# A change to a kernel

A Trainium2 kernel in raw Bass. Each change is traced through the code before it is run; then its result is given, and at the end why.

## The inputs

From the reference program:

~~~python
kernel_name = 'mk_xattn_ffn_d2_seqx_r8_7dc8a7'
~~~

The reference program's inputs, by name, type and shape:

~~~text
x: float32 [4, 256, 256]
itok_BxS_13_99985: int32 [4, 256]
ctx_2048: float32 [4, 256, 256]
itok_BxS_0_1023: int32 [4, 256]
L0_ffn_router_w: float32 [16, 256]
L0_ffn_w_gate: float32 [16, 256, 176]
L0_ffn_w_up: float32 [16, 256, 176]
L0_ffn_w_down: float32 [16, 176, 256]
L0_ffn_sh_gate: float32 [256, 704]
L0_ffn_sh_up: float32 [256, 704]
L0_ffn_sh_down: float32 [704, 256]
L0_ffn_sh_gate_w: float32 [256, 1]
L1_xattn_W_kvc: float32 [256, 64]
L1_xattn_W_dq: float32 [256, 96]
L1_xattn_W_uq: float32 [96, 2048]
L1_xattn_W_qr: float32 [96, 1024]
L1_xattn_W_uk: float32 [64, 2048]
L1_xattn_W_kr: float32 [64, 64]
L1_xattn_W_uv: float32 [64, 2048]
L1_xattn_W_o: float32 [2048, 256]
L1_ffn_w_gate: float32 [1024, 256]
L1_ffn_w_up: float32 [1024, 256]
L1_ffn_w_down: float32 [256, 1024]
~~~

## The kernel

This version passes the check below. Parts that the changes do not touch are left out, as marked.

~~~python
from contextlib import ExitStack
import numpy as np
import concourse.bass as bass
from concourse import mybir
F32 = mybir.dt.float32
F32R = mybir.dt.float32r
BF16 = mybir.dt.bfloat16
I32 = mybir.dt.int32
U32 = mybir.dt.uint32
ALU = mybir.AluOpType
ACT = mybir.ActivationFunctionType
AX_X = mybir.AxisListType.X
P = 128
BANK = 512
B, S, D = 4, 256, 256
N = B * S
NT = N // P
TB = S // P
KD = D // P
HALF = N // 2
NE0 = B
PER_EXPERT = 12500 // NE0
E, TOPK = 16, 4
I_MOE, I_SH = 176, 704
C_SH = -(-I_SH // P)
C_MOE = E * I_MOE // P
NCH = C_SH + C_MOE
GRP = 16
NGRP = C_MOE * P // GRP
H, HD, R, KVC, QC = 16, 128, 64, 64, 96
NPAIR = H // 2
LOOKBACK = 8
NEG = -1e30
SM_SCALE = float(np.float32(1.0) / np.sqrt(np.float32(HD + R)))
FI = 1024
NF = FI // P
QB = 128.0
EPS = 1e-5
ROUND = 12582912.0
K_ID = 0
K_ONE = K_ID + P
K_COS = K_ONE + P
K_SIN = K_COS + 2 * S
K_KEY = K_SIN + S
K_HAD = K_KEY + S
K_IOTA = K_HAD + P
K_MHALF = K_IOTA + E
K_RND = K_MHALF + NT
K_END = K_RND + 2
def odd(a):
    return bin(a).count("1") % 2 == 1
def build(nc, x_d, tok_d, seg_d, ctxT_d, router_d, gu_d, dn_d, kvc_d, dq_d, uq_d, uk_d, uv_d, qr_d, qrs_d,
          kr_d, wo_d, bit_d, const_d, out_d):
    comb_scr = nc.dram_tensor("comb_scratch", (E, I_MOE // GRP, N), F32, kind="Internal").ap()
    ctx = ExitStack()
    with ctx:
        def sb(name, shape, dt=F32, scope=ctx):
            return scope.enter_context(nc.sbuf_tensor(name, shape, dt))
        def sem(name):
            return ctx.enter_context(nc.semaphore(name))
        bank = [ctx.enter_context(nc.psum_tensor(f"bank{i}", [P, BANK], F32)) for i in range(8)]
        X = sb("X", [P, NT, D])
        const = sb("const", [P, K_END])
        ident = const[:, K_ID:K_ID + P]
        ones = const[:, K_ONE:K_ONE + P]
        cos2 = const[:, K_COS:K_COS + 2 * S]
        sin1 = const[:, K_SIN:K_SIN + S]
        keyix = const[:, K_KEY:K_KEY + S]
# ... lines 69 to 75 stand in the diff
        seg = sb("seg", [P, NT], I32)
        segf = sb("segf", [P, 2, NT])
        ge = sb("ge", [P, 3, NT])
        pick = sb("pick", [P, NE0, NT])
        stats = sb("stats", [P, NT, 6])
        mv = sb("mv", [P, 4, NT, 2])
        vare = sb("vare", [P, 4, NT])
        rstd = sb("rstd", [P, 4, NT])
        hn = sb("hn", [P, 2, D])
        dq_hi = sb("dq_hi", [P, KD, QC], F32R)
        dq_lo = sb("dq_lo", [P, KD, QC], F32R)
        rw = sb("rw", [P, KD, E + P])
        rw_hi = sb("rw_hi", [P, KD, E + P], F32R)
        rw_lo = sb("rw_lo", [P, KD, E + P], F32R)
# ... lines 90 to 107 left out
        m.update(place(2048,
                       {"ctxT": ([P, KD, N], F32)},
# ... lines 110 to 127 left out
        wo, bits, ctxT, bias, H_hi, H_lo, xr, K_hi, K_lo, V_hi, V_lo = [m[k] for k in (
            "wo bits ctxT bias H_hi H_lo xr K_hi K_lo V_hi V_lo").split()]
        aq_hi, aq_lo, bq_hi, bq_lo, vo_hi, vo_lo = [m[k] for k in "aq_hi aq_lo bq_hi bq_lo vo_hi vo_lo".split()]
# ... lines 131 to 149 left out
        with last:
# ... lines 151 to 160 left out
            F = sb("F", [P, 2, FI], F32, last)
# ... lines 162 to 171 left out
        with first:
            ctx_hi = sb("ctx_hi", [P, KD, N], F32R, first)
            ctx_lo = sb("ctx_lo", [P, KD, N], F32R, first)
# ... lines 175 to 187 left out
            with one:
# ... lines 189 to 191 left out
                asel = sb("asel", [P, 2, D], F32, one)
# ... lines 193 to 201 left out
        with moe:
# ... lines 203 to 215 left out
            logit = sb("logit", [P, NT, E], F32, moe)
            rmax = sb("rmax", [P, NT], F32, moe)
            prob = sb("prob", [P, NT, E], F32, moe)
            rsum = sb("rsum", [P, NT], F32, moe)
            top8 = sb("top8", [P, NT, 8], F32, moe)
            topix = sb("topix", [P, NT, 8], U32, moe)
            onehot = sb("onehot", [P, NT, TOPK, E], F32, moe)
            comb = sb("comb", [P, NT, E], F32, moe)
            combT = sb("combT", [E, N], F32, moe)
        xin = [sem(f"xin{i}") for i in range(2)]
        ctxin = [sem(f"ctxin{i}") for i in range(KD)]
        wq_in = [sem(f"win{i}") for i in range(4)]
        guin = [sem(f"guin{i}") for i in range(2)]
        dnin = [sem(f"dnin{i}") for i in range(2)]
# ... lines 230 to 238 stand in the diff
         gate_p, up_p, gs_a, gu_v, hid_v, hh_a, hl_v, down_p, x2_v, bsm_v, btot_g, bsc_v, bt_a, bc_v, bits_a,
         sf_v, bias_v) = [sem(n) for n in (
             "lg_v z_p sg_a sg_v rsh_v rex_a cmb_v cbt_p cbt_v cbw gh_a gl_g dh_a dl_g "
             "gate_p up_p gs_a gu_v hid_v hh_a hl_v down_p x2_v bsm_v btot_g bsc_v bt_a bc_v bits_a "
             "sf_v bias_v").split()]
        (ht3_p, ht3_a, ht3_v, qc_p, qc_a, qc_v, ab_p, rot_v, qm_v, qa_g, qh_a, ql_g, s_p, sm_v, nm_v, ex_a, rc_v,
         pn_g, pn_a, pt_p, ph_a, pl_v, o_p, oh_a, ol_v, y_p, x3_v) = [sem(n) for n in (
             "ht3_p ht3_a ht3_v qc_p qc_a qc_v ab_p rot_v qm_v qa_g qh_a ql_g s_p sm_v nm_v ex_a rc_v "
             "pn_g pn_a pt_p ph_a pl_v o_p oh_a ol_v y_p x3_v").split()]
        (had_a, hads_a, xa_v, xi_v, xs_v, xr_v, xt_p, xq_a, dg_v, db_p, db_a, bg_p, bu_p, bt_v, bs_a, bh_v, bhh_a,
         bhl_g, f_p, f1_a, ff_v, fm_v, fsc_v, fr_a, fc_v, ft_p, ft_a, fo_p, x4_v, outd) = [sem(n) for n in (
             "had_a hads_a xa_v xi_v xs_v xr_v xt_p xq_a dg_v db_p db_a bg_p bu_p bt_v bs_a bh_v bhh_a "
             "bhl_g f_p f1_a ff_v fm_v fsc_v fr_a fc_v ft_p ft_a fo_p x4_v outd").split()]
# ... lines 252 to 279 left out
            return 6 if t < TB else t % 2
        def prep_bank(u):
            return 2 + (u % 2 if u < EARLY else u % 4)
        def last_prep(u):
            return max((w for w in range(u) if prep_bank(w) == prep_bank(u)), default=None)
        def split3(eng, out, w_hi, w_lo, m_hi, m_lo, first, last, **kw):
            eng.matmul(out, w_hi, m_hi, start=first, stop=False, **kw)
            eng.matmul(out, w_hi, m_lo, start=False, stop=False, **kw)
            return eng.matmul(out, w_lo, m_hi, start=False, stop=last, **kw)
        @block.sync
# ... lines 290 to 297 stand in the diff
            sp.dma_start(dq[:, :, :], dq_d).then_inc(wq_in[0], 16)
            sp.dma_start(uq[:, :, :], uq_d).then_inc(wq_in[1], 16)
            sp.dma_start(uk[:, :, :], uk_d).then_inc(wq_in[1], 16)
            sp.dma_start(qr[:, :, :], qr_d).then_inc(wq_in[2], 16)
            sp.dma_start(qrs[:, :, :], qrs_d).then_inc(wq_in[2], 16)
            sp.dma_start(uv[:, :, :], uv_d).then_inc(wq_in[3], 16)
            sp.dma_start(wo[:, :, :], wo_d).then_inc(wq_in[3], 16)
            def load_gu(c):
                if c >= 2:
                    sp.wait_ge(gh_a, c - 1)
                    sp.wait_ge(gl_g, c - 1)
                sp.dma_start(gu_raw[:, c % 2, :], gu_d[c]).then_inc(guin[c % 2], 16)
            def load_dn(c):
                if c >= 2:
                    sp.wait_ge(dh_a, c - 1)
                    sp.wait_ge(dl_g, c - 1)
                sp.dma_start(dn_raw[:, c % 2, :], dn_d[c]).then_inc(dnin[c % 2], 16)
            def load_comb(r):
                if r == 0:
                    sp.wait_ge(cbw, 16)
                if r >= 2:
                    sp.wait_ge(hid_v, 2 * (C_SH + r - 1))
                src = comb_scr.rearrange("e g n -> (e g) n")[r * (P // GRP):(r + 1) * (P // GRP), :]
                sp.dma_start(combB[:, r % 2, :], src.unsqueeze(1).to_broadcast([P // GRP, GRP, N])
                             ).then_inc(cbin[r % 2], 16)
            def load_bits(i):
                if i == 0:
                    sp.wait_ge(pfree_v, NPREP)
                else:
                    sp.wait_ge(bt_a, i)
                sp.dma_start(bw[:, :], bit_d[i]).then_inc(bwin[i], 16)
# ... lines 329 to 333 left out
            for c in range(NCH):
# ... lines 335 to 337 left out
                if c == 3:
                    sp.wait_ge(cbt_v, 2)
                    sp.dma_start(comb_scr, combT[:, :].unsqueeze(1).to_broadcast([E, I_MOE // GRP, N])
                                 ).then_inc(cbw, 16)
                    load_comb(0)
                    load_comb(1)
                if c >= C_SH and 2 + c - C_SH < C_MOE:
                    load_comb(2 + c - C_SH)
                if c in (8, 12):
                    load_bits(c // 4 - 1)
            for t in range(NT):
                sp.wait_ge(x4_v, t + 1)
                sp.dma_start(out_d[t * P:(t + 1) * P, :], X[:, t, :]).then_inc(outd, 16)
            sp.wait_ge(outd, 16 * NT)
        @block.gpsimd
# ... lines 353 to 371 stand in the diff
                    lo(kvc_lo[:, :, :], kvc[:, :, :], kvc_hi[:, :, :])
                    lo(kr_lo[:, :, :], kr[:, :, :], kr_hi[:, :, :])
                    lo(dq_lo[:, :, :], dq[:, :, :], dq_hi[:, :, :]).then_inc(wsp_g, 1)
                if t == 2:
                    pool.wait_ge(wsp_a, 2)
                    lo(aq_lo[:, :, R:3 * R], qr[:, :, :], aq_hi[:, :, R:3 * R])
                if t == 3:
                    lo(bq_lo[:, :, :], qrs[:, :, :], bq_hi[:, :, :]).then_inc(wsp_g, 1)
            for z in range(4):
                u = PREP.index(("K", z // 2, z % 2, 1))
                pool.wait_ge(pfree_v, u + 1)
                pool.tensor_tensor(kA[:, z % 2, :], kA[:, z % 2, :], kB[:, z % 2, :], ALU.add).then_inc(kk_g, 1)
# ... lines 384 to 389 left out
                pool.tensor_tensor(dn_lo[:, c % 2, :], dn_raw[:, c % 2, :], dn_hi[:, c % 2, :].bitcast(F32),
                                   ALU.subtract).then_inc(dl_g, 1)
            lo_gu(0)
            for c in range(NCH):
                if c + 1 < NCH:
                    lo_gu(c + 1)
                lo_dn(c)
                if c in (6, 10, 14):
                    i = (c - 6) // 4
                    pool.wait_ge(bsm_v, i + 1)
# ... lines 400 to 406 stand in the diff
            def share01(i):
                r = i % 2
                pool.wait_ge(rc_v, 2 * i + 1)
                if i >= 1:
                    pool.wait_ge(ql_g, i)
                pool.tensor_tensor(pr[:, r, 0:2, :], pr[:, r, 0:2, :],
                                   srec[:, r, 0:2].unsqueeze(2).to_broadcast([P, 2, S]), ALU.mult).then_inc(pn_g, 1)
            def q_add(i):
                r = i % 2
                pool.wait_ge(rot_v, i + 1)
# ... lines 417 to 421 left out
                pool.tensor_tensor(Q[R:P, r, 0:S], Q[R:P, r, 0:S], rot[R:P, r, :], ALU.add).then_inc(qa_g, 1)
                pool.wait_ge(qa_g, 2 * i + 1)
                pool.tensor_tensor(Q[0:R, r, S:2 * S], Q[0:R, r, S:2 * S], rot[0:R, r, :], ALU.add
# ... lines 425 to 428 left out
                pool.tensor_tensor(Q_lo[:, i % 2, :], Q[:, i % 2, :], Q_hi[:, i % 2, :].bitcast(F32), ALU.subtract
                                   ).then_inc(ql_g, 1)
            for i in range(SLOTS):
                if 0 <= i - 1 < PAIRS:
                    q_lo(i - 1)
                if 0 <= i - 3 < PAIRS:
                    share01(i - 3)
                if i < PAIRS:
                    q_add(i)
                if side(i + 1, "turn") is not None:
# ... lines 439 to 445 stand in the diff
                n, c = divmod(v, NF)
                pool.tensor_tensor(hp_lo[n][:, c, :], hp[:, v % 2, :], hp_hi[n][:, c, :].bitcast(F32), ALU.subtract
# ... lines 448 to 456 stand in the diff
                act.wait_ge(ctxin[k], 16)
                copy(ctx_hi[:, k, :], ctxT[:, k, :]).then_inc(cx_a, 1)
            act.wait_ge(rin, 16)
            copy(rw_hi[:, :, :], rw[:, :, :]).then_inc(rw_a, 1)
            def hi1(t):
                act.wait_ge(hT_p, t + 1)
                if t >= 2:
                    act.wait_ge(mm1_p, 2 * (t - 1))
                copy(hT_hi[:, t % 2, :, :], bank[0][:, 0:D].rearrange("p (k q) -> p k q", k=KD)
                     ).then_inc(hT_a, 1)
            def silu1(t):
                act.wait_ge(sel_v, NE0 * (t + 1))
                if t >= 2:
                    act.wait_ge(gpr_v, t - 1)
                act.activation(asil[:, t % 2, :], asel[:, t % 2, :], ACT.Silu).then_inc(sil_a, 1)
            def hi2(t):
                act.wait_ge(gT_p, t + 1)
                if t >= 2:
                    act.wait_ge(mm2_p, 2 * (t - 1))
# ... lines 476 to 491 left out
            def prepare(u):
# ... lines 493 to 506 left out
                if unit[0] == "M":
                    src = b[0:QC, :].rearrange("p (j s c) -> p j s c", s=2, c=KVC)
                    js = slice(4 * unit[1], 4 * unit[1] + 4)
                    copy(aq_hi[:, js, 0:R], src[:, :, 0, :])
                    copy(aq_hi[:, js, 3 * R:4 * R], src[:, :, 1, :]).then_inc(pevac_a, 1)
                if unit[0] == "VO":
                    copy(vo_hi[:, 2 * unit[1]:2 * unit[1] + 2, :], b[:, :].rearrange("p (j d) -> p j d", j=2)
                         ).then_inc(pevac_a, 1)
            for i in range(-1, NT + 5):
                if 0 <= i - 1 < NT:
                    hi2(i - 1)
                if 0 <= i + 1 < NT:
                    hi1(i + 1)
                if 0 <= i < NT:
                    silu1(i)
                if 0 <= i - 4 < NT:
                    hi_h(i - 4, ht2_p, ht2_a, bank[6])
                if i in (3, 4):
                    split_weights(i - 3)
                if 0 <= i - NT - 1 < EARLY:
                    prepare(i - NT - 1)
            for u in range(EARLY, NPREP):
                prepare(u)
            def hi_gu(c):
                act.wait_ge(guin[c % 2], 16 * (c // 2 + 1))
                if c >= 2:
                    act.wait_ge(up_p, 2 * (c - 1))
                copy(gu_hi[:, c % 2, :], gu_raw[:, c % 2, :]).then_inc(gh_a, 1)
            def hi_dn(c):
                act.wait_ge(dnin[c % 2], 16 * (c // 2 + 1))
                if c >= 2:
                    act.wait_ge(down_p, 2 * (c - 1))
                copy(dn_hi[:, c % 2, :], dn_raw[:, c % 2, :]).then_inc(dh_a, 1)
            act.wait_ge(pfree_v, NPREP)
            hi_gu(0)
# ... lines 542 to 628 left out
            for i in range(SLOTS):
                if side(i - 1, "turn") is not None:
                    hi_h(side(i - 1, "turn"), ht3_p, ht3_a, bank[1][:, S:2 * S])
                if side(i - 1, "queries") is not None:
# ... lines 633 to 690 left out
        def _(pe):
# ... lines 692 to 707 left out
            def product1(t, b0, w_hi, w_lo, ready, free, done):
                pe.wait_ge(ready, t + 1)
                for z in range(2):
                    if t >= 1:
                        pe.wait_ge(free, NE0 * (t - 1) + 2 * z + 2)
                    cols = slice(z * BANK, (z + 1) * BANK)
                    for k in range(KD):
                        out = bank[b0 + z][:, :]
                        pe.matmul(out, w_hi[:, t % 2, k, :], ctx_hi[:, k, cols], start=(k == 0), stop=False)
                        pe.matmul(out, w_hi[:, t % 2, k, :], ctx_lo[:, k, cols], start=False, stop=False)
                        e = pe.matmul(out, w_lo[:, t % 2, k, :], ctx_hi[:, k, cols], start=False, stop=(k == KD - 1))
                    e.then_inc(done, 1)
            def turn3(t, ready, free, done, bk):
# ... lines 721 to 725 left out
                e.then_inc(done, 1)
            def route(t):
                pe.wait_ge(ht2_v, t + 1)
                for k in range(KD):
                    tile = slice(t * P, (t + 1) * P)
                    e = split3(pe, bank[7][:, t * E:(t + 1) * E], H_hi[:, k, tile], H_lo[:, k, tile],
                               rw_hi[:, k, 0:E], rw_lo[:, k, 0:E], k == 0, k == KD - 1)
                e.then_inc(rt_p, 1)
            def prepare(u):
                unit, b = PREP[u], bank[prep_bank(u)]
                if last_prep(u) is not None:
                    pe.wait_ge(pfree_v, last_prep(u) + 1)
                if unit[0] == "kvT":
                    pe.wait_ge(sel_v, NE0 * NT)
                    pe.wait_ge(wsp_g, 1)
                    cols = slice(unit[1] * HALF, (unit[1] + 1) * HALF)
                    for k in range(KD):
                        e = split3(pe, b[:, :], kvc_hi[:, k, :], kvc_lo[:, k, :], ctx_hi[:, k, cols],
                                   ctx_lo[:, k, cols], k == 0, k == KD - 1)
                elif unit[0] == "K":
                    _, eo, n, ab = unit
                    pe.wait_ge(x1_v, NE0 * NT)
# ... lines 748 to 755 left out
                                         ident[0:KVC, 0:KVC])
                elif unit[0] == "M":
                    pe.wait_ge(wq_in[1], 32)
                    for x in range(8):
                        h = 8 * unit[1] + x
                        e = pe.matmul(b[0:QC, x * KVC:(x + 1) * KVC], uq[:, h, :], uk[:, h, :], start=True, stop=True)
                else:
                    pe.wait_ge(wq_in[3], 32)
                    for x in range(4):
                        h = 4 * unit[1] + x
# ... lines 766 to 772 stand in the diff
                    pe.wait_ge(cx_v, 1)
                    pe.wait_ge(cx_g, 1)
                if 0 <= i < NT:
                    product1(i, 2, hT_hi, hT_lo, hT_v, sel_v, mm1_p)
                if 0 <= i - 1 < NT:
                    turn2(i - 1)
                if 0 <= i + 1 < NT:
                    turn1(i + 1)
                if 0 <= i - 2 < NT:
                    product1(i - 2, 4, gT_hi, gT_lo, gT_v, x1_v, mm2_p)
                if 0 <= i - 4 < NT:
                    turn3(i - 4, hn2_v, ht2_v, ht2_p, bank[6])
                if i - 5 == 0:
                    pe.wait_ge(rw_v, 1)
# ... lines 787 to 792 left out
            def shared_gate(n):
                for k in range(KD):
                    cols = slice(n * HALF, (n + 1) * HALF)
                    e = split3(pe, bank[4 + n][:, :], rw_hi[:, k, E:E + P], rw_lo[:, k, E:E + P], H_hi[:, k, cols],
# ... lines 797 to 821 left out
            def turn_comb(v):
# ... lines 823 to 825 left out
                for t in range(NT):
                    e = turn(bank[2 * (v % 2) + t // 4][0:E, (t % 4) * P:(t % 4 + 1) * P], comb[:, t, :])
# ... lines 828 to 830 left out
            pe.wait_ge(ht2_v, NT)
# ... lines 832 to 855 left out
            def queries(i):
# ... lines 857 to 868 left out
                if side(i - 1, "turn") is not None:
                    pe.wait_ge(ht3_v, side(i - 1, "turn") + 1)
                if side(i - 1, "queries") is not None:
# ... lines 872 to 932 left out
            for i in range(SLOTS):
# ... lines 934 to 945 left out
                if side(i, "turn") is not None:
                    pe.wait_ge(rot_v, i + 1)
                    turn3(side(i, "turn"), hn3_v, ht3_v, ht3_p, bank[1][:, S:2 * S])
                if side(i, "queries") is not None:
# ... lines 950 to 953 left out
            def products(v):
# ... lines 955 to 958 left out
                for g in range(2):
                    if before is not None:
# ... lines 961 to 1018 left out
        def _(dve):
            links = [0]
            def link(ins):
                links[0] += 1
                ins.then_inc(ch_v, 1)
                dve.wait_ge(ch_v, links[0])
            def lo(out, in_, hi):
                return dve.tensor_tensor(out, in_, hi.bitcast(F32), ALU.subtract)
            def copy(out, in_):
                return dve.tensor_copy(out, in_)
            def moments(l, t):
                link(dve.bn_stats(stats[:, t, :], X[:, t, :]))
                link(dve.bn_aggr(mv[:, l, t, :], stats[:, t, :]))
            def normal(out, l, t):
                return dve.tensor_scalar(out, X[:, t, :], mv[:, l, t, 0:1], rstd[:, l, t:t + 1], ALU.subtract,
                                         ALU.mult)
            dve.wait_ge(xin[0], 16)
            moments(0, 0)
            dve.tensor_scalar(vare[:, 0, 0:1], mv[:, 0, 0, 1:2], EPS, None, ALU.add).then_inc(ln_v, 1)
            dve.wait_ge(tin, 32)
            for e_ in range(3):
                link(dve.tensor_scalar(ge[:, e_, :], tok[:, :], float((e_ + 1) * PER_EXPERT), None, ALU.is_ge))
            dve.tensor_scalar(pick[:, 0, :], ge[:, 0, :], -1.0, 1.0, ALU.mult, ALU.add)
            dve.tensor_tensor(pick[:, 1, :], ge[:, 0, :], ge[:, 1, :], ALU.subtract)
            dve.tensor_tensor(pick[:, 2, :], ge[:, 1, :], ge[:, 2, :], ALU.subtract)
# ... lines 1044 to 1055 stand in the diff
            def lo1(t):
# ... lines 1057 to 1076 stand in the diff
                dve.tensor_tensor(gpr[:, t % 2, :], asil[:, t % 2, :], asel[:, t % 2, :], ALU.mult
                                  ).then_inc(gpr_v, 1)
            def lo2(t):
# ... lines 1080 to 1091 stand in the diff
            def lo_h(t, ta, tv, bk):
                dve.wait_ge(ta, t + 1)
                tile = slice(t * P, (t + 1) * P)
                lo(H_lo[:, :, tile], bk[:, 0:D].rearrange("p (k q) -> p k q", k=KD),
                   H_hi[:, :, tile]).then_inc(tv, 1)
            def prepare(u):
                unit, b = PREP[u], bank[prep_bank(u)]
                if unit[0] == "K":
                    _, eo, n, ab = unit
                    dve.wait_ge(pps_p, u + 1)
                    if ab == 0:
# ... lines 1103 to 1110 left out
                    dve.tensor_tensor(dst[:, n, :].rearrange("p (b s) -> p b s", b=2),
                                      b[:, :].rearrange("p (b s) -> p b s", b=2),
                                      table.unsqueeze(1).to_broadcast([P, 2, S]), ALU.mult).then_inc(pfree_v, 1)
                    return
                dve.wait_ge(pevac_a, NCOPIED[u])
                if unit[0] == "kvT":
                    cols = slice(unit[1] * HALF, (unit[1] + 1) * HALF)
                    link(lo(kvT_lo[:, cols], b[0:KVC, :], kvT_hi[:, cols]))
                    dve.engine_nop().then_inc(kvT_v, 1)
                if unit[0] == "M":
                    src = b[0:QC, :].rearrange("p (j s c) -> p j s c", s=2, c=KVC)
                    js = slice(4 * unit[1], 4 * unit[1] + 4)
                    lo(aq_lo[:, js, 0:R], src[:, :, 0, :], aq_hi[:, js, 0:R])
                    link(lo(aq_lo[:, js, 3 * R:4 * R], src[:, :, 1, :], aq_hi[:, js, 3 * R:4 * R]))
                if unit[0] == "VO":
                    js = slice(2 * unit[1], 2 * unit[1] + 2)
                    link(lo(vo_lo[:, js, :], b[:, :].rearrange("p (j d) -> p j d", j=2), vo_hi[:, js, :]))
                dve.engine_nop().then_inc(pfree_v, 1)
            def key_lo(eo, n):
                dve.wait_ge(kh_a, 2 * eo + n + 1)
                dve.wait_ge(kk_g, 2 * eo + n + 1)
# ... lines 1132 to 1156 stand in the diff
                    dve.wait_ge(rw_a, 1)
                    lo(rw_lo[:, :, :], rw[:, :, :], rw_hi[:, :, :]).then_inc(rw_v, 1)
                if 0 <= i - NT - 1 < EARLY:
                    prepare(i - NT - 1)
            for u in range(EARLY, NPREP):
                if PREP[u][0] == "K" and PREP[u][3] == 0 and PREP[u][1]:
                    key_lo(0, PREP[u][2])
                prepare(u)
                if PREP[u][0] == "VO" and PREP[u][1] < 2:
                    key_lo(1, PREP[u][1])
            dve.wait_ge(rt_p, NT)
            copy(logit[:, :, :], bank[7][:, 0:NT * E].rearrange("p (t e) -> p t e", t=NT)).then_inc(lg_v, 1)
            dve.wait_ge(lg_v, 1)
            link(dve.tensor_reduce(rmax[:, :], logit[:, :, :], AX_X, ALU.max))
            dve.tensor_tensor(prob[:, :, :], logit[:, :, :], rmax[:, :].unsqueeze(2).to_broadcast([P, NT, E]),
                              ALU.subtract).then_inc(rsh_v, 1)
            def routing():
                dve.wait_ge(rex_a, 1)
                link(dve.tensor_reduce(rsum[:, :], prob[:, :, :], AX_X, ALU.add))
                link(dve.reciprocal(rsum[:, :], rsum[:, :]))
                link(dve.tensor_tensor(prob[:, :, :], prob[:, :, :], rsum[:, :].unsqueeze(2).to_broadcast([P, NT, E]),
                                       ALU.mult))
                for t in range(NT):
                    ins = dve.max(top8[:, t, :], prob[:, t, :])
                link(ins)
                for t in range(NT):
                    ins = dve.max_index(topix[:, t, :], top8[:, t, :], prob[:, t, :])
                link(ins)
                link(dve.tensor_tensor(onehot[:, :, :, :], iota,
                                       topix[:, :, 0:TOPK].unsqueeze(3).to_broadcast([P, NT, TOPK, E]), ALU.is_equal))
                link(dve.tensor_reduce(comb[:, :, :], onehot[:, :, :, :].rearrange("p t k e -> p t e k"), AX_X,
                                       ALU.add))
                link(dve.tensor_tensor(comb[:, :, :], comb[:, :, :], prob[:, :, :], ALU.mult))
                link(dve.tensor_reduce(rsum[:, :], comb[:, :, :], AX_X, ALU.add))
                link(dve.tensor_scalar(rsum[:, :], rsum[:, :], 1e-9, None, ALU.max))
                link(dve.reciprocal(rsum[:, :], rsum[:, :]))
                dve.tensor_tensor(comb[:, :, :], comb[:, :, :], rsum[:, :].unsqueeze(2).to_broadcast([P, NT, E]),
                                  ALU.mult).then_inc(cmb_v, 1)
            def hidden(v):
# ... lines 1196 to 1198 left out
                dve.tensor_tensor(gup[:, v % 2, :], gsil[:, v % 2, :], bank[2 * (v % 2) + 1][:, :], ALU.mult
                                  ).then_inc(gu_v, 1)
                if v < 2:
                    dve.wait_ge(sg_a, v + 1)
                    half = sgB[:, v * HALF:(v + 1) * HALF]
                    dve.tensor_scalar(half, half, 0.5, 0.5, ALU.mult, ALU.add).then_inc(sg_v, 1)
# ... lines 1205 to 1214 left out
                dve.tensor_tensor(hid[:, v % 2, :], gup[:, v % 2, :], weight[:, n * HALF:(n + 1) * HALF], ALU.mult
                                  ).then_inc(hid_v, 1)
            def lo_hid(v):
# ... lines 1218 to 1220 left out
                lo(hid_lo[:, v % 4, :], hid[:, v % 2, :], hid_hi[:, v % 4, :]).then_inc(hl_v, 1)
            def see(t):
                link(dve.tensor_scalar(bias[:, t, :], keyix, segf[:, 0, t:t + 1], NEG, ALU.is_gt, ALU.mult))
                link(dve.tensor_scalar(sbias[:, :], keyix, segf[:, 1, t:t + 1], NEG, ALU.is_lt, ALU.mult))
                dve.tensor_tensor(bias[:, t, :], bias[:, t, :], sbias[:, :], ALU.add).then_inc(bias_v, 1)
                dve.wait_ge(bias_v, t + 1)
            for v in range(UNITS + 1):
                if v == 4:
                    routing()
                if v == VT:
                    for z in range(2):
                        dve.wait_ge(cbt_p, 1)
                        copy(combT[:, z * BANK:(z + 1) * BANK], bank[2 * (v % 2) + z][0:E, :]).then_inc(cbt_v, 1)
# ... lines 1234 to 1237 left out
                if v in (12, 20, 28):
                    i = (v - 12) // 8
                    dve.wait_ge(bwin[i], 16)
                    dve.tensor_reduce(bsum[:, i:i + 1], bw[:, :], AX_X, ALU.add, apply_absolute_value=True
                                      ).then_inc(bsm_v, 1)
                if v in (13, 21, 29):
                    i = (v - 13) // 8
                    dve.wait_ge(btot_g, i + 1)
                    link(dve.tensor_scalar(bscale[:, i:i + 1], btot[:, i:i + 1], 1.0 / (FI * D), EPS, ALU.mult,
# ... lines 1247 to 1249 left out
                    dve.wait_ge(bits_a, (v - 15) // 8 + 1)
                    dve.tensor_scalar(bw[:, :], bw[:, :], ROUND - 1.0, ROUND + 1.0, ALU.max, ALU.min
                                      ).then_inc(bc_v, 1)
                if 34 <= v < 34 + NT:
                    see(v - 34)
            def x2(b_):
                dve.wait_ge(down_p, UNITS - 1 + b_ // 2)
                dve.tensor_tensor(X[:, TB * b_:TB * (b_ + 1), :], X[:, TB * b_:TB * (b_ + 1), :],
                                  bank[4 + b_][:, :].rearrange("p (u d) -> p u d", u=TB), ALU.add).then_inc(x2_v, 1)
            def moments3(t):
                dve.wait_ge(x2_v, t // TB + 1)
# ... lines 1261 to 1267 stand in the diff
            def lo_q(b_, bk):
                dve.wait_ge(qc_a, b_ + 1)
                cols = slice(b_ * S, (b_ + 1) * S)
                lo(q_lo[:, cols], bk[0:QC, :], q_hi[:, cols]).then_inc(qc_v, 1)
            x2(0)
            for t in range(TB):
                moments3(t)
            x2(1)
            for t in range(TB):
                norm3(t)
# ... lines 1278 to 1283 left out
            def rotate(i):
# ... lines 1285 to 1288 left out
                dve.tensor_tensor(rot[:, r, :], bank[1][:, 0:S], sin1, ALU.mult).then_inc(rot_v, 1)
                dve.tensor_tensor(Q[:, r, :], bank[0][:, :], cos2, ALU.mult).then_inc(qm_v, 1)
            def masked(i, h):
# ... lines 1292 to 1295 left out
                for u in range(TB):
                    z = 2 * h + u
                    dve.tensor_tensor_reduce(sc[:, r, z, :], bank[2 + h][:, u * S:(u + 1) * S],
                                             bias[:, TB * b_ + u, :], 1.0, -3.0e38, ALU.add, ALU.max,
                                             smax[:, r, z:z + 1]).then_inc(sm_v, 1)
                if h:
                    dve.wait_ge(sm_v, 4 * (i + 1))
                    dve.tensor_scalar(nmax[:, r, :], smax[:, r, :], -SM_SCALE, None, ALU.mult).then_inc(nm_v, 1)
# ... lines 1304 to 1306 left out
            def lo_p(i):
                for h in range(2):
                    dve.wait_ge(ph_a, 2 * i + h + 1)
                    lo(pT_lo[:, i % 2, h, :], bank[4 + h][:, :], pT_hi[:, i % 2, h, :]).then_inc(pl_v, 1)
            def lo_o(i):
                dve.wait_ge(oh_a, i + 1)
                lo(o_lo[:, i % 2, :], bank[6][:, 0:S], o_hi[:, i % 2, :]).then_inc(ol_v, 1)
            def x3(b_):
                dve.wait_ge(y_p, NPAIR * (b_ + 1))
                for u in range(TB):
                    t = TB * b_ + u
                    dve.tensor_tensor(X[:, t, :], X[:, t, :], bank[7][:, u * D:(u + 1) * D], ALU.add
                                      ).then_inc(x3_v, 1)
            def moments4(t):
                dve.wait_ge(x3_v, t + 1)
# ... lines 1322 to 1328 stand in the diff
                link(dve.reciprocal(xrec[:, t:t + 1], xinv[:, t:t + 1]))
                link(dve.tensor_scalar(xr[:, t, :], hn[:, t % 2, :], xrec[:, t:t + 1], ROUND, ALU.mult, ALU.add))
                dve.tensor_scalar(xr[:, t, :], xr[:, t, :], ROUND - QB, ROUND + QB - 1.0, ALU.max, ALU.min
                                  ).then_inc(xr_v, 1)
            def diagonal(t):
                if t >= 2:
                    dve.wait_ge(xt_p, t - 1)
                dve.tensor_scalar(diag[:, t % 2, :], ident, xinv[:, t:t + 1], None, ALU.mult).then_inc(dg_v, 1)
            for i in range(X3_LAG + NPAIR * (B - 1) + 1):
                if side(i - 1, "turn") is not None:
                    lo_h(side(i - 1, "turn"), ht3_a, ht3_v, bank[1][:, S:2 * S])
                if side(i - 1, "queries") is not None:
                    lo_q(side(i - 1, "queries"), bank[1][:, S:2 * S])
                if side(i, "turn") is not None:
# ... lines 1343 to 1355 left out
                if side(i + 1, "turn") is not None:
# ... lines 1357 to 1367 left out
            def gate_b(v):
# ... lines 1369 to 1373 left out
                dve.tensor_tensor(gt[:, v % 2, :], bank[unit_bank(v, 0)][:, :], invB[:, n * HALF:(n + 1) * HALF],
                                  ALU.mult).then_inc(bt_v, 1)
            def up_b(v):
# ... lines 1377 to 1380 left out
                dve.tensor_tensor(hp[:, v % 2, :], gsl[:, v % 2, :], bank[unit_bank(v, 1)][:, :], ALU.mult
                                  ).then_inc(bh_v, 1)
            def butterfly(t):
# ... lines 1384 to 1387 left out
                for z, op in enumerate((ALU.add, ALU.subtract)):
                    ins = dve.tensor_tensor(F[:, r, z * BANK:(z + 1) * BANK], bank[4][:, :], f1[:, r, :], op)
                    ins.then_inc(ff_v, 1)
            def feature_scale(t):
# ... lines 1392 to 1394 left out
                link(dve.tensor_scalar(fm[:, t:t + 1], fm[:, t:t + 1], fu[:, t:t + 1], EPS, ALU.mult, ALU.max))
                link(dve.tensor_scalar(fi[:, t:t + 1], fm[:, t:t + 1], 1.0 / QB, None, ALU.mult))
                link(dve.reciprocal(fr[:, t:t + 1], fi[:, t:t + 1]))
                dve.tensor_tensor(fs[:, t:t + 1], fr[:, t:t + 1], fu[:, t:t + 1], ALU.mult).then_inc(fsc_v, 1)
# ... lines 1399 to 1402 left out
            def x4(t):
                link(dve.tensor_scalar(fo[:, t:t + 1], fi[:, t:t + 1], bscale[:, 2:3], None, ALU.mult))
                dve.wait_ge(fo_p, t + 1)
                dve.scalar_tensor_tensor(out=X[:, t, :], in0=bank[final_bank(t)][:, 0:D], scalar=fo[:, t:t + 1],
                                         in1=X[:, t, :], op0=ALU.mult, op1=ALU.add).then_inc(x4_v, 1)
# ... lines 1408 to 1414 left out
            link(dve.tensor_scalar(fu[:, :], xinv[:, :], bscale[:, 1:2], float(1.0 / np.sqrt(FI)), ALU.mult,
                                   ALU.mult))
# ... lines 1417 to 1434 left out
def constants():
# ... lines 1436 to 1438 left out
    half = R // 2
    inv = (np.float32(1.0) / np.float32(10000.0) ** (np.arange(half, dtype=np.float32) / np.float32(half)))
    ang = np.arange(S, dtype=np.float32)[:, None] * inv.astype(np.float32)
    cos, sin = np.cos(ang).T.astype(np.float32), np.sin(ang).T.astype(np.float32)
    cos, sin = np.concatenate([cos, cos]), np.concatenate([-sin, sin])
    k[0:R, K_COS:K_COS + S] = 1.0
    k[R:P, K_COS:K_COS + S] = cos
    k[0:R, K_COS + S:K_COS + 2 * S] = cos
    k[R:P, K_COS + S:K_COS + 2 * S] = 1.0
    k[:, K_SIN:K_SIN + S] = np.concatenate([sin, sin])
    k[:, K_KEY:K_KEY + S] = np.arange(S)
    k[:, K_HAD:K_HAD + P] = [[-1.0 if odd(a & b) else 1.0 for b in range(P)] for a in range(P)]
    k[:, K_IOTA:K_IOTA + E] = np.arange(E)
    k[:, K_MHALF:K_MHALF + NT] = -0.5
    k[:, K_RND] = ROUND
    k[:, K_RND + 1] = -ROUND
    return k
def kernel(x, itok_BxS_13_99985, ctx_2048, itok_BxS_0_1023, L0_ffn_router_w, L0_ffn_w_gate, L0_ffn_w_up,
           L0_ffn_w_down, L0_ffn_sh_gate, L0_ffn_sh_up, L0_ffn_sh_down, L0_ffn_sh_gate_w, L1_xattn_W_kvc,
           L1_xattn_W_dq, L1_xattn_W_uq, L1_xattn_W_qr, L1_xattn_W_uk, L1_xattn_W_kr, L1_xattn_W_uv, L1_xattn_W_o,
           L1_ffn_w_gate, L1_ffn_w_up, L1_ffn_w_down):
    import concourse.bacc as bacc
    from concourse.bass_utils import run_bass_kernel_spmd
    a = np.asarray
    c = np.ascontiguousarray
    def rows(w):
        w = a(w)
# ... lines 1466 to 1468 left out
    def columns(w, shared):
        w, shared = a(w), a(shared)
        pad = np.zeros((D, C_SH * P - I_SH), shared.dtype)
        flat = np.concatenate([shared, pad, w.transpose(1, 0, 2).reshape(D, E * I_MOE)], axis=1)
# ... lines 1473 to 1475 left out
    dn = np.concatenate([down, np.zeros((C_SH * P - I_SH, D), down.dtype), a(L0_ffn_w_down).reshape(E * I_MOE, D)])
# ... lines 1477 to 1491 left out
    arrays = {
        "x": a(x).reshape(NT, P, D).transpose(1, 0, 2), "tok": by_token(itok_BxS_13_99985),
        "seg": by_token(itok_BxS_0_1023), "ctxT": rows(a(ctx_2048).reshape(N, D).T),
# ... lines 1495 to 1506 left out
~~~

## The check

Each version is built for the chip and then run in the instruction-level simulator with its race detector on. The run must end, and the outputs must be finite and agree with the reference within bounds. A version can fail by a data race, a semaphore race, a deadlock, NaN or inf, wrong values, a read of memory that it has not written, or a refusal by the build. The simulator fills memory that was never written with NaN and refuses most reads of bytes that still belong to an earlier tile. The race detector takes semaphore waits and drains, with what follows from them, as order. Queue order serves between TensorE's matmuls and transposes, except in the row-tile case below; on another engine it does not order a compute instruction's write after an earlier compute instruction's read, whatever the distance. It also counts as data races, when nothing orders them, two engines on one PSUM bank and 32-partition quadrant, reads included; two matmuls from different row tiles of one tiling mode into one bank and quadrant; and two Pool instructions in which different Q7 cores both read or both write the same 16 partitions, the cores being counted from each operand's start partition. A wait on an engine's compute instruction covers its earlier compute instructions. Most reads of SBUF or PSUM bytes last written under another tensor's name are refused, padding included.

## Change 1, to the kernel above

~~~diff
--- before.py
+++ after.py
@@ -69,7 +69,7 @@
         had1 = const[:, K_HAD:K_HAD + P]
         expix = const[:, K_IOTA:K_IOTA + E].unsqueeze(1).to_broadcast([P, TOPK, E])
         iota = expix.unsqueeze(1).to_broadcast([P, NT, TOPK, E])
-        mhalf = const[:, K_MHALF:K_MHALF + NT]
+        mhalf = sb("mhalf", [P, NT])
         rnd = const[:, K_RND:K_RND + 1]
         nrnd = const[:, K_RND + 1:K_RND + 2]
         tok = sb("tok", [P, NT], I32)
@@ -230,9 +230,9 @@
         cbin = [sem(f"cbin{i}") for i in range(2)]
         bwin = [sem(f"bwin{i}") for i in range(3)]
         (cin, tin, ch_v, ln_v, ln_p, hn_v, hT_p, hT_a, hT_v, hn2_v, hn3_v, mm1_p, sel_v, sil_a, gpr_v, gT_p, gT_a, gT_v, mm2_p,
-         x1_v, ht2_p, ht2_a, ht2_v, rt_p, cx_a, cx_v, cx_g, rin, rw_a, rw_v) = [sem(n) for n in (
+         x1_v, ht2_p, ht2_a, ht2_v, rt_p, cx_a, cx_v, cx_g, rin, idin, mh_g, st_v, mn_v, rw_a, rw_v) = [sem(n) for n in (
              "cin tin ch_v ln_v ln_p hn_v hT_p hT_a hT_v hn2_v hn3_v mm1_p sel_v sil_a gpr_v gT_p gT_a gT_v mm2_p "
-             "x1_v ht2_p ht2_a ht2_v rt_p cx_a cx_v cx_g rin rw_a rw_v").split()]
+             "x1_v ht2_p ht2_a ht2_v rt_p cx_a cx_v cx_g rin idin mh_g st_v mn_v rw_a rw_v").split()]
         (pps_p, pfree_v, pw_a, pw_v, pevac_a, kvT_v, kk_g, kh_a, kl_v, vz_v, wsp_a, wsp_g) = [sem(n) for n in (
             "pps_p pfree_v pw_a pw_v pevac_a kvT_v kk_g kh_a kl_v vz_v wsp_a wsp_g").split()]
         (lg_v, z_p, sg_a, sg_v, rsh_v, rex_a, cmb_v, cbt_p, cbt_v, cbw, gh_a, gl_g, dh_a, dl_g,
@@ -290,8 +290,9 @@
         def _(sp):
             for i in range(2):
                 sp.dma_start(X[:, 4 * i:4 * i + 4, :], x_d[:, 4 * i:4 * i + 4, :]).then_inc(xin[i], 16)
-            sp.dma_start(tok[:, :], tok_d).then_inc(tin, 16)
-            sp.dma_start(seg[:, :], seg_d).then_inc(tin, 16)
+                if i == 0:
+                    sp.dma_start(tok[:, :], tok_d).then_inc(tin, 16)
+                    sp.dma_start(seg[:, :], seg_d).then_inc(tin, 16)
             sp.dma_start(rw[:, :, :], router_d).then_inc(rin, 16)
             sp.dma_start(kvc[:, :, :], kvc_d).then_inc(wq_in[0], 16)
             sp.dma_start(kr[:, :, :], kr_d).then_inc(wq_in[0], 16)
@@ -353,19 +354,22 @@
         def _(pool):
             def power(l, t, n):
                 return pool.tensor_tensor(rstd[:, l, t:t + n], vare[:, l, t:t + n], mhalf[:, 0:n], ALU.pow)
+            pool.memset(mhalf[:, :], -0.5).then_inc(mh_g, 1)
             pool.memset(V_hi[:, :, :].bitcast(F32), 0.0)
             pool.memset(V_lo[:, :, :].bitcast(F32), 0.0).then_inc(vz_v, 1)
+            pool.wait_ge(mh_g, 1)
             def lo(out, in_, hi):
                 return pool.tensor_tensor(out, in_, hi.bitcast(F32), ALU.subtract)
-            pool.wait_ge(cin, 16)
             pool.wait_ge(ln_v, 1)
             power(0, 0, 1).then_inc(ln_p, 1)
-            pool.wait_ge(cx_a, KD)
-            lo(ctx_lo[:, 1, :], ctxT[:, 1, :], ctx_hi[:, 1, :]).then_inc(cx_g, 1)
+            pool.wait_ge(cx_a, 1)
+            lo(ctx_lo[:, 0, :], ctxT[:, 0, :], ctx_hi[:, 0, :]).then_inc(cx_g, 1)
             pool.wait_ge(ln_v, 2)
-            power(0, 1, NT - 1).then_inc(ln_p, 1)
+            power(0, 1, NT // 2 - 1).then_inc(ln_p, 1)
+            pool.wait_ge(ln_v, 3)
+            power(0, NT // 2, NT // 2).then_inc(ln_p, 1)
             for t in range(NT):
-                pool.wait_ge(ln_v, 2 + t + 1)
+                pool.wait_ge(ln_v, 3 + t + 1)
                 power(1, t, 1).then_inc(ln_p, 1)
                 if t == 1:
                     pool.wait_ge(wsp_a, 1)
@@ -400,7 +404,7 @@
                     pool.partition_all_reduce(btot[:, i:i + 1], bsum[:, i:i + 1], P, bass.bass_isa.ReduceOp.add
                                               ).then_inc(btot_g, 1)
             def power2(t):
-                pool.wait_ge(ln_v, 2 + NT + t + 1)
+                pool.wait_ge(ln_v, 3 + NT + t + 1)
                 power(2, t, 1).then_inc(ln_p, 1)
             for t in range(TB + 1):
                 power2(t)
@@ -439,7 +443,7 @@
                     power2(side(i + 1, "turn"))
                 if i >= X3_LAG and (i - X3_LAG) % NPAIR in (0, 1):
                     t = TB * ((i - X3_LAG) // NPAIR) + (i - X3_LAG) % NPAIR
-                    pool.wait_ge(ln_v, 2 + 2 * NT + t + 1)
+                    pool.wait_ge(ln_v, 3 + 2 * NT + t + 1)
                     power(3, t, 1).then_inc(ln_p, 1)
             for v in range(2 * NF):
                 pool.wait_ge(bhh_a, v + 1)
@@ -448,9 +452,10 @@
                                    ).then_inc(bhl_g, 1)
         @block.scalar
         def _(act):
+            act.dma_start(const[:, 0:K_COS], const_d[:, 0:K_COS]).then_inc(idin, 16)
             for k in range(KD):
                 act.dma_start(ctxT[:, k, :], ctxT_d[:, k, :]).then_inc(ctxin[k], 16)
-            act.dma_start(const[:, :], const_d).then_inc(cin, 16)
+            act.dma_start(const[:, K_COS:], const_d[:, K_COS:]).then_inc(cin, 16)
             def copy(out, in_):
                 return act.activation(out, in_, ACT.Copy)
             for k in range(KD):
@@ -766,7 +771,7 @@
                         e = pe.matmul(b[(h % 2) * KVC:(h % 2 + 1) * KVC, (x // 2) * D:(x // 2 + 1) * D], uv[:, h, :],
                                       wo[:, h, :], start=True, stop=True)
                 e.then_inc(pps_p, 1)
-            pe.wait_ge(cin, 16)
+            pe.wait_ge(idin, 16)
             for i in range(-1, NT + 5):
                 if i == 0:
                     pe.wait_ge(cx_a, KD)
@@ -1044,12 +1049,8 @@
             copy(pick[:, 3, :], ge[:, 2, :])
             copy(segf[:, 0, :], seg[:, :])
             link(dve.tensor_scalar(segf[:, 1, :], seg[:, :], float(-LOOKBACK), None, ALU.add))
-            dve.wait_ge(cx_a, 1)
-            lo(ctx_lo[:, 0, :], ctxT[:, 0, :], ctx_hi[:, 0, :]).then_inc(cx_v, 1)
-            dve.wait_ge(ln_p, 1)
             def norm1(t):
-                if t >= 1:
-                    dve.wait_ge(ln_p, 2)
+                dve.wait_ge(ln_p, 1 if t == 0 else 2 if t < NT // 2 else 3)
                 if t >= 2:
                     dve.wait_ge(hT_p, t - 1)
                 normal(h1n[:, t % 2, :], 0, t).then_inc(hn_v, 1)
@@ -1057,20 +1058,22 @@
                 dve.wait_ge(hT_a, t + 1)
                 lo(hT_lo[:, t % 2, :, :], bank[0][:, 0:D].rearrange("p (k q) -> p k q", k=KD),
                    hT_hi[:, t % 2, :, :]).then_inc(hT_v, 1)
-            def select(t, out, b0, made, done, first_in):
-                for e_ in range(NE0):
-                    dve.wait_ge(made, 2 * t + e_ // 2 + 1)
-                    src = bank[b0 + e_ // 2][:, (e_ % 2) * D:(e_ % 2 + 1) * D]
-                    if e_ == 0 and first_in is None:
-                        ins = dve.tensor_scalar(out, src, pick[:, 0, t:t + 1], None, ALU.mult)
-                    else:
-                        ins = dve.scalar_tensor_tensor(out=out, in0=src, scalar=pick[:, e_, t:t + 1], in1=out,
-                                                       op0=ALU.mult, op1=ALU.add)
-                    ins.then_inc(done, 1)
-                    dve.wait_ge(done, NE0 * t + e_ + 1)
-            def sel1(t):
-                select(t, asel[:, t % 2, :], 2, mm1_p, sel_v, None)
+            def select(t, e_, out, b0, made, done, first_in):
+                if e_:
+                    dve.wait_ge(done, NE0 * t + e_)
+                dve.wait_ge(made, 2 * t + e_ // 2 + 1)
+                src = bank[b0 + e_ // 2][:, (e_ % 2) * D:(e_ % 2 + 1) * D]
+                if e_ == 0 and first_in is None:
+                    ins = dve.tensor_scalar(out, src, pick[:, 0, t:t + 1], None, ALU.mult)
+                else:
+                    ins = dve.scalar_tensor_tensor(out=out, in0=src, scalar=pick[:, e_, t:t + 1], in1=out,
+                                                   op0=ALU.mult, op1=ALU.add)
+                ins.then_inc(done, 1)
+            def sel1(t, e_):
+                if 0 <= t < NT:
+                    select(t, e_, asel[:, t % 2, :], 2, mm1_p, sel_v, None)
             def gprod(t):
+                dve.wait_ge(sel_v, NE0 * (t + 1))
                 dve.wait_ge(sil_a, t + 1)
                 if t >= 2:
                     dve.wait_ge(gT_p, t - 1)
@@ -1080,12 +1083,20 @@
                 dve.wait_ge(gT_a, t + 1)
                 lo(gT_lo[:, t % 2, :, :], bank[1][:, 0:D].rearrange("p (k q) -> p k q", k=KD),
                    gT_hi[:, t % 2, :, :]).then_inc(gT_v, 1)
-            def x1(t):
-                select(t, X[:, t, :], 4, mm2_p, x1_v, X)
-                moments(1, t)
+            def x1(t, e_):
+                if 0 <= t < NT:
+                    select(t, e_, X[:, t, :], 4, mm2_p, x1_v, X)
+            def stats2(t):
+                dve.wait_ge(x1_v, NE0 * (t + 1))
+                dve.bn_stats(stats[:, t, :], X[:, t, :]).then_inc(st_v, 1)
+            def mean2(t):
+                dve.wait_ge(st_v, t + 1)
+                dve.bn_aggr(mv[:, 1, t, :], stats[:, t, :]).then_inc(mn_v, 1)
+            def variance2(t):
+                dve.wait_ge(mn_v, t + 1)
                 dve.tensor_scalar(vare[:, 1, t:t + 1], mv[:, 1, t, 1:2], EPS, None, ALU.add).then_inc(ln_v, 1)
             def norm2(t):
-                dve.wait_ge(ln_p, 2 + t + 1)
+                dve.wait_ge(ln_p, 3 + t + 1)
                 if t >= 2:
                     dve.wait_ge(ht2_p, t - 1)
                 normal(hn[:, t % 2, :], 1, t).then_inc(hn2_v, 1)
@@ -1132,25 +1143,42 @@
                 cols = slice(n * HALF, (n + 1) * HALF)
                 lo(K_lo[:, eo, cols], kA[:, n, :], K_hi[:, eo, cols]).then_inc(kl_v, 1)
             norm1(0)
-            for t in range(1, NT):
-                dve.wait_ge(xin[t // 4], 16)
+            for t in range(1, NT // 2):
                 moments(0, t)
-            dve.tensor_scalar(vare[:, 0, 1:NT], mv[:, 0, 1:NT, 1], EPS, None, ALU.add).then_inc(ln_v, 1)
+            dve.tensor_scalar(vare[:, 0, 1:NT // 2], mv[:, 0, 1:NT // 2, 1], EPS, None, ALU.add).then_inc(ln_v, 1)
+            dve.wait_ge(cx_a, 2)
+            lo(ctx_lo[:, 1, :], ctxT[:, 1, :], ctx_hi[:, 1, :]).then_inc(cx_v, 1)
             for i in range(-1, NT + 5):
                 if 0 <= i - 1 < NT:
                     lo2(i - 1)
                 if 0 <= i + 1 < NT:
                     lo1(i + 1)
-                if 0 <= i < NT:
-                    sel1(i)
+                sel1(i, 0)
+                if 0 <= i - 3 < NT:
+                    stats2(i - 3)
+                sel1(i, 1)
+                if 0 <= i - 3 < NT:
+                    mean2(i - 3)
+                sel1(i, 2)
+                if 0 <= i - 3 < NT:
+                    variance2(i - 3)
+                sel1(i, 3)
                 if 0 <= i + 2 < NT:
                     norm1(i + 2)
                 if 0 <= i < NT:
                     gprod(i)
-                if 0 <= i - 2 < NT:
-                    x1(i - 2)
+                if i == -1:
+                    dve.wait_ge(xin[1], 16)
+                    for t in range(NT // 2, NT):
+                        moments(0, t)
+                    dve.tensor_scalar(vare[:, 0, NT // 2:NT], mv[:, 0, NT // 2:NT, 1], EPS, None, ALU.add
+                                      ).then_inc(ln_v, 1)
+                x1(i - 2, 0)
                 if 0 <= i - 3 < NT:
                     norm2(i - 3)
+                x1(i - 2, 1)
+                x1(i - 2, 2)
+                x1(i - 2, 3)
                 if 0 <= i - 4 < NT:
                     lo_h(i - 4, ht2_a, ht2_v, bank[6])
                 if i == 3:
@@ -1261,7 +1289,7 @@
                 moments(2, t)
                 dve.tensor_scalar(vare[:, 2, t:t + 1], mv[:, 2, t, 1:2], EPS, None, ALU.add).then_inc(ln_v, 1)
             def norm3(t):
-                dve.wait_ge(ln_p, 2 + NT + t + 1)
+                dve.wait_ge(ln_p, 3 + NT + t + 1)
                 if t >= 2:
                     dve.wait_ge(ht3_p, t - 1)
                 normal(hn[:, t % 2, :], 2, t).then_inc(hn3_v, 1)
@@ -1322,7 +1350,7 @@
                 moments(3, t)
                 dve.tensor_scalar(vare[:, 3, t:t + 1], mv[:, 3, t, 1:2], EPS, None, ALU.add).then_inc(ln_v, 1)
             def quantise(t):
-                dve.wait_ge(ln_p, 2 + 2 * NT + t + 1)
+                dve.wait_ge(ln_p, 3 + 2 * NT + t + 1)
                 link(normal(hn[:, t % 2, :], 3, t))
                 link(dve.tensor_reduce(ax[:, t:t + 1], hn[:, t % 2, :], AX_X, ALU.max, apply_absolute_value=True))
                 link(dve.tensor_scalar(xinv[:, t:t + 1], ax[:, t:t + 1], EPS, 1.0 / QB, ALU.max, ALU.mult))
~~~

### Trace

1. Hunks in diff order.
 - `mhalf` becomes its own SBUF tensor [P, 8], no longer a slice of `const`.
 - Semaphores `idin`, `mh_g`, `st_v`, `mn_v` are added.
 - SP issues `tok` and `seg` between the two X loads.
 - Pool memsets `mhalf`, drops `pool.wait_ge(cin, 16)`, takes `ctx_lo` k=0, and splits the power over tiles 1..7 into 1..3 and 4..7. Its `ln_v` thresholds rise by one.
 - ACT splits the `const` load: columns 0:K_COS on `idin`, the rest on `cin`.
 - PE replaces its `cin` wait with `idin`.
 - DVE takes `ctx_lo` k=1, splits `norm1`, cuts `select` into four steps, and cuts the layer-1 moments into `stats2`, `mean2` and `variance2`. Its `ln_p` thresholds rise by one.

2. `mhalf`. `pool.memset(mhalf[:, :], -0.5).then_inc(mh_g, 1)` writes all eight columns. `pool.wait_ge(mh_g, 1)` precedes the first `power`, whose widest slice is `mhalf[:, 0:4]`. Every core works on its own partitions, and the wait also covers the writer. All operands are SBUF fp32, legal for Pool. The line that closes it is the `mh_g` wait.

3. `ln_v` and `ln_p` counts. DVE increments `ln_v` for tile 0 (1), tiles 1..3 (2), tiles 4..7 (3), then `variance2(t)` (4+t). Pool waits 1, 2, 3, then `3 + t + 1`, and its `ln_p` results carry the same numbers. `norm1` waits 1 for t=0, 2 for t=1..3 and 3 for t=4..7; `norm2(t)` waits `3 + t + 1`. Layers 2 and 3 use `3 + NT + t + 1` and `3 + 2 * NT + t + 1`. All agree.

4. Does the start deadlock? DVE issues `norm1(0)` after `ln_p` 1, which needs only `ln_v` 1 and `mh_g`. Pool then needs `cx_a` 1 from ACT, and `ln_v` 2 from DVE, which is issued before DVE waits `cx_a` 2. At i=-1 DVE runs `lo1(0)`: PE `turn1(0)` needs `idin` and `hn_v` 1, and ACT `hi1(0)` follows. Then `norm1(1)` waits `ln_p` 2. `xin[1]` is waited before `moments(0, 4..7)`, which raise `ln_v` to 3. `norm1(4)` comes at i=2. No cycle.

5. Middle trip, i=5, on DVE. The order is `lo2(4)`, `lo1(6)`, `sel1(5,0)`, `stats2(2)`, `sel1(5,1)`, `mean2(2)`, `sel1(5,2)`, `variance2(2)`, `sel1(5,3)`, `norm1(7)`, `gprod(5)`, `x1(3,0)`, `norm2(2)`, `x1(3,1..3)`, `lo_h(1)`. `stats2(2)` waits `x1_v` 12, reached by `x1(2,3)` at i=4. `mean2` waits `st_v` 3, `variance2` waits `mn_v` 3, and `norm2(2)` waits `ln_p` 6. Pool gets there after `wsp_a` 1, which ACT gives around its i=3. `power(1,2)` comes before Pool's `wsp_a` 2 wait, so nothing circles. Last trips: `x1(7)` runs at i=9 and tile 7's statistics at i=10, inside `range(-1, 13)`.

6. Are read-after-write pairs inside `select` still ordered? Step e_ waits `NE0 * t + e_` before using `out`; `gprod` waits `sel_v` `NE0 * (t + 1)`. The Trainium skill's VectorE page says that the drain between two Vector instructions does not make a read-after-write safe, so these waits matter, and they are present. Writing `asel` slot t%2 again after `gprod(t-2)` is covered: `lo2(t-1)` waits `gT_a`, which follows from PE's turn and its inputs; `gprod` itself waits `sil_a`, which covers ACT's read. PE's bank reuse waits `sel_v` or `x1_v` at `NE0 * (t - 1) + 2 * z + 2`, counts which the new steps still produce in order.

7. `ctx_lo`. Pool writes k=0 after `cx_a` 1, DVE writes k=1 after `cx_a` 2, and PE waits `cx_v` 1 and `cx_g` 1. The halves are disjoint. `pick` and `segf` are covered by the `link` on `segf[:, 1, :]`, since a wait on a compute instruction covers the earlier compute instructions of its engine.

8. The `const` split. `ident` and `ones` are columns 0:K_COS, the first load, and PE's `pe.wait_ge(idin, 16)` covers the transposes. DVE's `diagonal` reads `ident` long after depending on PE results, so that is ordered. The second load, `const[:, K_COS:]`, holds `cos2`, `sin1`, `keyix`, `had1`, `expix`/`iota`, `rnd` and `nrnd`. Who waits on it? The old file had `pool.wait_ge(cin, 16)` before the first `power` and `pe.wait_ge(cin, 16)` before PE's loop. DVE inherited the order through `ln_p`, and ACT through PE results. Both waits are gone, and no added line waits on `cin`.

9. Can another wait stand in for it? `ctxin[k]` belongs to the DMAs issued before it on the ACT queue, and `idin` to one issued still earlier. The Trainium skill's DMA page says that two DMAs on one queue are not ordered in completion, and that only the full semaphore count shows that all data landed. Waits on earlier loads, even on the same queue, therefore say nothing of the later one. ACT proceeds to `act.wait_ge(ctxin[k], 16)` and its copies without a wait on `cin`.

10. First readers. `iota` is read in `routing()`, `keyix` in `see(t)`, `sin1` and `cos2` in `rotate`. Still earlier, DVE's `prepare` for a "K" unit multiplies a bank by `table`; the lines that pick `table` are left out, though the cos/sin tables in `const` are the likely source. The printed path into `routing` is `rt_p`, `lg_v`, `rex_a` and `link` waits: PE, DVE and ACT work, none of it following from `cin`. In practice the load lands microseconds earlier, so values should be right, but between a load and a DVE read the race detector takes only waits and drains, with what follows from them, as order. A write by DMA and a read by DVE without a chain is a data race.

11. Could an unprinted line wait on `cin`? Several DVE, ACT and PE ranges are left out, among them the eight lines in DVE's `prepare` and PE's opening lines. A wait there would close the question; none is printed, and the old Pool and PE waits made one unnecessary. This is the main uncertainty.

12. Weighing. Counts, startup, the interleaved selection and `mhalf` all close. The open fault is that the second part of `const` has no printed waiter after the removal of both `cin` waits. It holds on every schedule and is first met at DVE's first read of those constants. The forecast is a data race between the `const[:, K_COS:]` load and its readers.

Verdict before the run: it fails with a data race (chance of passing: 30 in 100).

### Result

The version failed with a data race.

~~~text
RaceCondition: Single-core race (core 0)
READ(const) without proper synchronization with prior op WRITE(const) that updates cin to 16, but this READ only waited on cin >= 0. The prior op is SDMA packets on HWDGE queue of Activation (qActDynamicHW) engines 0,1,2,3,4,5,6,7,8,9,10,11,12,13,14,15 (#3 on engine 0).
Prior Instruction I-937 : ACT DMACopy out=[dt.float32@const_set+256:[[1434, 128], [1, 1178]]] in=[dt.float32@consts_dram_set+256:[[1434, 128], [1, 1178]]] queue=qActDynamicHW mode=Copy oob_is_err=True cce_op=AluOpType.bypass single_packet=False ant_dge_precooked=True  update:S[cin]+=16
Current Instruction I-7513 : DVE TensorTensor wait:S[pps_p]>=5 out=[dt.float32@kA_set:[[1024, 128], [1, 512]]] in=[dt.float32@bank2_set:[[512, 128], [1, 512]], dt.float32@const_set+256:[[1434, 128], [0, 2], [1, 256]]] op=AluOpType.mult  update:S[pfree_v]++1
~~~

## Trying a fix

Steps 8 to 10 found it. `I-937` is the load of `const[:, K_COS:]`, raising `cin` to 16; `I-7513` is the "K" product in DVE's `prepare`, after `pps_p` 5. DVE must wait `cin` 16 there; its later readers, and engines awaiting its results, inherit it.

~~~diff
--- before.py
+++ after.py
@@ -1111,4 +1111,5 @@
                     _, eo, n, ab = unit
                     dve.wait_ge(pps_p, u + 1)
+                    dve.wait_ge(cin, 16)
                     if ab == 0:
                         table = cos2[:, eo * S:(eo + 1) * S]
~~~

The wait asks for the full count of the load's only increment, and the load depends on no DVE result, so it adds no cycle. `iota`, `keyix`, `sin1` and `cos2` are read later on DVE. ACT's `had1` and rounding constants likely follow DVE results. The remaining risk is an unprinted reader on ACT or PE without that chain, or a later fault that the first stop hid; both look small. Chance of passing: 88 in 100.

The patched version passed the check.

The run confirms that the wait orders this read and every later reader the check met; the patched version was not run on a chip. The patch cures the fault and keeps the split load. After the first "K" unit the repeated wait adds nothing. That ACT's readers of `had1` and the rounding constants follow DVE results was a guess at left-out lines. PE's "K" branch, beside `pe.wait_ge(x1_v, NE0 * NT)`, is another place to mend, untried.

## Why change 1 failed

Data brought by a DMA may be read behind a wait on that load's own full count, or behind work that follows from such a wait, not behind waits on earlier loads of the same queue. The Trainium skill's DMA page agrees, and in this kernel the check found nothing else that ordered DVE's read after the load. Before the change, PE's `cin` wait ahead of its products, and Pool's ahead of `ln_p`, carried that order to DVE.

On a chip nothing guarantees the tables arrive first, so stale factors are possible, though unlikely given the time that passes; no chip run shows it.

The trace in hindsight. The forecast was right, and for the right cause: steps 8 to 10 hold, and they named DVE's `table` multiply as the early reader. The choice of `table` stood on left-out lines; `const_set+256` in the message confirms it. Step 11's doubt is settled for this read: no unprinted wait ordered it. The patched version's pass bears out the counts of step 3.

To carry over. When one load is split under two semaphores and the waits on the old one are removed or renamed, list every reader of each part, on every engine, and find the wait that leads to that part's own semaphore.
